# Filler matmuls on both row halves of the array during the prologue's first score products

A Trainium2 kernel in raw Bass, reviewed for correctness before it was run.

## The reference

~~~python
import numpy as np
import jax
import jax.numpy as jnp
def _softmax(x, axis=-1):
    return jax.nn.softmax(x, axis=axis)
def _gelu(x):
    return jax.nn.gelu(x, approximate=True)
def _silu(x):
    return jax.nn.silu(x)
def _sigmoid(x):
    return jax.nn.sigmoid(x)
def _layernorm(x, axis=-1, eps=1e-05):
    m = jnp.mean(x, axis=axis, keepdims=True)
    v = jnp.var(x, axis=axis, keepdims=True)
    return (x - m) / jnp.sqrt(v + eps)
def _scatter_add(tgt, idx, src, axis=0):
    return tgt.at[idx].add(src)
def _segment_sum(src, seg, n):
    return jax.ops.segment_sum(src, seg, n)
kernel_name = 'mk_xattn_ffn_d1_seqx_r4_b64dce'
def setup_inputs(seed: int=0):
    np.random.seed(seed)
    _w = jnp.asarray
    def _rec_inputs():
        import jax
        import jax.numpy as jnp
        _rk = jax.random.key(seed)
        x = -0.0002928 + 1 * jax.random.normal(jax.random.fold_in(_rk, 1), (8, 512, 256), jnp.float32)
        _lenS = 512 - jax.random.randint(jax.random.fold_in(_rk, 7), (8,), 0, max(1, 512 // 4) + 1, jnp.int32)
        _lenS2 = 512 - jax.random.randint(jax.random.fold_in(_rk, 8), (8,), 0, max(1, 512 // 4) + 1, jnp.int32)
        _ctx_1024P = jax.random.normal(jax.random.fold_in(_rk, 11), (8, 16, 256), jnp.float32)
        _ctx_1024c = jax.random.dirichlet(jax.random.fold_in(_rk, 511), 0.3 * jnp.ones((16,), jnp.float32), (8, 512))
        _ctx_1024t = jnp.einsum('bsk,bkd->bsd', _ctx_1024c, _ctx_1024P)
        _ctx_1024t = _ctx_1024t * jax.lax.rsqrt(jnp.mean(jnp.square(_ctx_1024t)) + 1e-12) * 0.953939
        ctx_1024 = -1.39393e-06 + 0.999914 * (_ctx_1024t + 0.3 * jax.random.normal(jax.random.fold_in(_rk, 611), (8, 512, 256), jnp.float32))
        return (x, ctx_1024)
    x, ctx_1024 = _rec_inputs()
    def _L0_xattn_setup():
        import jax, jax.numpy as jnp
        import numpy as np
        import math
        NUM_HEADS = 16
        SIZE = 256
        HEAD_SIZE = SIZE // NUM_HEADS
        B, S = (2, 512)
        def _split_heads(x):
            b, s, _ = x.shape
            return x.reshape(b, s, NUM_HEADS, HEAD_SIZE).transpose(0, 2, 1, 3)
        key = jax.random.key(seed)
        ks = jax.random.split(key, 11)
        sc = 1.0 / math.sqrt(SIZE)
        inp = {'q': jax.random.normal(ks[0], (B, S, SIZE), dtype=jnp.float32), 'k': jax.random.normal(ks[1], (B, S, SIZE), dtype=jnp.float32), 'v': jax.random.normal(ks[2], (B, S, SIZE), dtype=jnp.float32), 'Wq': jax.random.normal(ks[3], (SIZE, SIZE), dtype=jnp.float32) * sc, 'bq': jax.random.normal(ks[4], (SIZE,), dtype=jnp.float32) * sc, 'Wk': jax.random.normal(ks[5], (SIZE, SIZE), dtype=jnp.float32) * sc, 'bk': jax.random.normal(ks[6], (SIZE,), dtype=jnp.float32) * sc, 'Wv': jax.random.normal(ks[7], (SIZE, SIZE), dtype=jnp.float32) * sc, 'bv': jax.random.normal(ks[8], (SIZE,), dtype=jnp.float32) * sc, 'Wo': jax.random.normal(ks[9], (SIZE, SIZE), dtype=jnp.float32) * sc, 'bo': jax.random.normal(ks[10], (SIZE,), dtype=jnp.float32) * sc}
        return inp
    _L0_xattn_all = _L0_xattn_setup()
    _L0_xattn_in = {k: v for k, v in _L0_xattn_all.items() if k in ('Wq', 'bq', 'Wk', 'bk', 'Wv', 'bv', 'Wo', 'bo')}
    del _L0_xattn_all
    def _L0_ffn_setup():
        import jax, jax.numpy as jnp
        import numpy as np
        NUM_GEMMS = 8
        HIDDEN = 256
        INTER = 1024
        key = jax.random.key(seed)
        k_x, k_w1, k_b1, k_w2, k_b2 = jax.random.split(key, 5)
        x = jax.random.normal(k_x, (8, 512, HIDDEN), dtype=jnp.float32)
        s1 = 1.0 / np.sqrt(HIDDEN)
        s2 = 1.0 / np.sqrt(INTER)
        W1 = jax.random.uniform(k_w1, (NUM_GEMMS, INTER, HIDDEN), jnp.float32, -s1, s1)
        b1 = jax.random.uniform(k_b1, (NUM_GEMMS, INTER), jnp.float32, -s1, s1)
        W2 = jax.random.uniform(k_w2, (NUM_GEMMS, HIDDEN, INTER), jnp.float32, -s2, s2)
        b2 = jax.random.uniform(k_b2, (NUM_GEMMS, HIDDEN), jnp.float32, -s2, s2)
        return {'x': x, 'W1': W1, 'b1': b1, 'W2': W2, 'b2': b2}
    _L0_ffn_all = _L0_ffn_setup()
    _L0_ffn_in = {k: v for k, v in _L0_ffn_all.items() if k in ('W1', 'b1', 'W2', 'b2')}
    del _L0_ffn_all
    return {'x': x, 'ctx_1024': ctx_1024, 'L0_xattn_Wq': _L0_xattn_in['Wq'], 'L0_xattn_bq': _L0_xattn_in['bq'], 'L0_xattn_Wk': _L0_xattn_in['Wk'], 'L0_xattn_bk': _L0_xattn_in['bk'], 'L0_xattn_Wv': _L0_xattn_in['Wv'], 'L0_xattn_bv': _L0_xattn_in['bv'], 'L0_xattn_Wo': _L0_xattn_in['Wo'], 'L0_xattn_bo': _L0_xattn_in['bo'], 'L0_ffn_W1': _L0_ffn_in['W1'], 'L0_ffn_b1': _L0_ffn_in['b1'], 'L0_ffn_W2': _L0_ffn_in['W2'], 'L0_ffn_b2': _L0_ffn_in['b2']}
def reference(x, ctx_1024, L0_xattn_Wq, L0_xattn_bq, L0_xattn_Wk, L0_xattn_bk, L0_xattn_Wv, L0_xattn_bv, L0_xattn_Wo, L0_xattn_bo, L0_ffn_W1, L0_ffn_b1, L0_ffn_W2, L0_ffn_b2):
    import jax
    import jax.numpy as jnp
    def _L0_xattn_ref(q, k, v, Wq, bq, Wk, bk, Wv, bv, Wo, bo):
        import jax, jax.numpy as jnp
        import numpy as np
        import math
        NUM_HEADS = 16
        SIZE = 256
        HEAD_SIZE = SIZE // NUM_HEADS
        B, S = (2, 512)
        def _split_heads(x):
            b, s, _ = x.shape
            return x.reshape(b, s, NUM_HEADS, HEAD_SIZE).transpose(0, 2, 1, 3)
        qh = _split_heads(q @ Wq.T + bq) / math.sqrt(HEAD_SIZE)
        kh = _split_heads(k @ Wk.T + bk)
        vh = _split_heads(v @ Wv.T + bv)
        scores = jnp.einsum('bhqd,bhkd->bhqk', qh, kh)
        attn = jax.nn.softmax(scores, axis=-1)
        ctx = jnp.einsum('bhqk,bhkd->bhqd', attn, vh)
        ctx = ctx.transpose(0, 2, 1, 3).reshape(q.shape[0], -1, SIZE)
        return ctx @ Wo.T + bo
    def _L0_ffn_ref(x, W1, b1, W2, b2):
        import jax, jax.numpy as jnp
        import numpy as np
        NUM_GEMMS = 8
        HIDDEN = 256
        INTER = 1024
        orig_shape = x.shape
        token_num = int(np.prod(orig_shape[:-1]))
        m = token_num // NUM_GEMMS
        xg = x.reshape(NUM_GEMMS, m, HIDDEN)
        h1 = jnp.einsum('gmh,goh->gmo', xg, W1) + b1[:, None, :]
        h2 = jnp.einsum('gmo,gho->gmh', h1, W2) + b2[:, None, :]
        return h2.reshape(orig_shape)
    x = x + _L0_xattn_ref(_layernorm(x, axis=-1), ctx_1024, ctx_1024, L0_xattn_Wq, L0_xattn_bq, L0_xattn_Wk, L0_xattn_bk, L0_xattn_Wv, L0_xattn_bv, L0_xattn_Wo, L0_xattn_bo)
    x = x + _L0_ffn_ref(_layernorm(x, axis=-1), L0_ffn_W1, L0_ffn_b1, L0_ffn_W2, L0_ffn_b2)
    return x
_drawn_inputs = setup_inputs
def setup_inputs(seed=0):
    import zlib
    import numpy as np
    out = dict(_drawn_inputs(seed))
    spreads = {}
    factors = {'L0_xattn_bq': 4.595, 'L0_xattn_bk': 8.0, 'L0_ffn_b1': 3.302, 'L0_ffn_b2': 3.791}
    for name, (base, spread) in spreads.items():
        noise = np.random.default_rng([zlib.crc32(name.encode()), seed]).standard_normal(out[name].shape)
        drawn = base * np.exp(spread * noise) if base else spread * noise
        out[name] = jnp.asarray(drawn.astype(out[name].dtype))
    for name, factor in factors.items():
        out[name] = (out[name] * factor).astype(out[name].dtype)
    return out
~~~

## The kernel before

This version passed the check below.

Parts that the change does not touch are left out, as marked.

~~~python
from contextlib import ExitStack
import concourse.bass as bass
from concourse import mybir
F32 = mybir.dt.float32
F32R = mybir.dt.float32r
ALU = mybir.AluOpType
ACT = mybir.ActivationFunctionType
AX = mybir.AxisListType
P = 128
B = 8
S = 512
D = 256
H = 16
HD = D // H
INTER = 1024
C = S // P
F = D // P
OC = INTER // P
QUADS = H // 4
UNITS = QUADS * 16
LEAD = 28
FIRST_LEAD = 26
EPS = 1e-5
SCALE = float(HD) ** -0.5
SLOTS = ((0, 0), (1, 0), (0, 1))
HALF = 64
KN, KS = HALF - 1, HALF
PAIRS = H // 2
LAST = B - 1
B2_STEPS = 11
WQ, WK, WV, WO = range(4)
SPLITS = ((0, 0), (1, 0), (0, 1))
ST_HEADS = ((0, 0), (0, 1), (1, 0), (1, 1))
NAT_HEADS = ((0, 1), (0, 0), (1, 1), (1, 0))
STACKS = 2 * len(SLOTS) * 16
FIRST_ORDER = ((1, 0), (1, 1), (0, 0), (0, 1))
QK_ORDER = ((1, 0), (0, 0), (1, 1), (0, 1))
FIRST_BANKS = (0, 1, 5, 6)
FIRST_XT_BANKS = (3, 4)
FIRST_V_BANKS = (2, 7)
CHAIN = (("qk", 0), ("qk", 1), ("qk", 2), ("qk", 3), ("wo", 0), ("wo", 1), ("v", 0), ("v", 1))
LINKS = len(CHAIN)
CHAIN_BANKS = (2, 0, 1, 2, 0, 1, 2, 0)
QK_BANKS, WO_BANKS, V_BANKS = CHAIN_BANKS[:4], CHAIN_BANKS[4:6], CHAIN_BANKS[6:]
YT_BANKS = (1, 2)
Z_BANKS = (1, 2)
W21_BANKS = (0, 1)
MAXT_BANKS = (2, 1, 2, 0)
CHAIN_UNITS = ((2, 2, 3, 3, 4, 4), (5, 6, 7, 7, 7, 8), (10, 10, 11, 11, 11, 12), (14, 15, 15, 15, 15, 15), (18, 19, 19, 19, 19, 20), (21, 22, 22, 23, 24, 24), (27, 27, 27, 27, 28, 28), (29, 30, 30, 31, 31, 31), (34, 34, 35, 35, 36, 36))
YT_UNITS = (36, 36, 36, 36, 38, 38, 39, 39)
Z_UNITS = (43, 43, 43, 43, 47, 47, 47, 48)
W21_UNITS = (51, 51, 52, 52, 52, 53, 55, 55, 59, 59, 60, 63, 63, 63, 63, 66)
LAST_W21_UNITS = (50, 50, 51, 52, 55, 55, 55, 57, 60, 60, 60, 61, 61, 62, 63, 63)
MAXT_UNITS = ((54, 55), (6, 7), (23, 24), (39, 40))
PV_AT = 1
ODD_AT = (35, 1)
JOIN_AT = (37, 2)
EVEN_AT = (19, 49)
MASK_AT = (29, 60)
HI_AT = (8, 13, 17, 20)
LO_AT = (9, 15, 19, 21)
W21_HI_AT = 2
W21_LO_AT = 3
ATTN_AT = (51, 15)
NORM_AT = 33
YT_HI_AT = 39
YT_LO_AT = 40
X_SPLIT_AT = 47
CTX_SPLIT_AT = 45
STATS_AT = 13
INVERT_AT = (43, 7)
MAX_AT = (57, 9, 24, 43)
Y_AT = (25, 28)
V_AT = (33, 36)
OUT_AT = (49, 53)
LAST_ST = 44
LAST_WO_BANKS = (4, 5, 6, 2)
LAST_SUMS_BANK, LAST_INV_BANK = 3, 7
LAST_YT_BANKS = (4, 5)
LAST_Z_BANKS = (0, 1, 3, 7)
LAST_WARM_BANK = 3
def xattn_ffn(nc, x, xT, ctxT, wqT, bq, wkT, bk, wvT, bv, woT, bo, w1, b1, w2T, b2, out):
    with ExitStack() as stack:
        def sb(name, shape, dt=F32):
            return stack.enter_context(nc.sbuf_tensor(name, shape, dt))
        def pb(name):
            return stack.enter_context(nc.psum_tensor(name, [P, S], F32))
        def sem(name):
            return stack.enter_context(nc.semaphore(name))
        ident = sb("ident", [P, P])
        ones = sb("ones", [P, P])
        pick = sb("pick", [P, 4, 2])
        half_lo = sb("half_lo", [P, 1])
# ... lines 94 to 145 left out
        inv_dram = nc.dram_tensor("inv_dram", (4, 2, S), F32, kind="Internal").ap()
        ln_dram = nc.dram_tensor("ln_dram", (2, S), F32, kind="Internal").ap()
# ... lines 148 to 258 left out
        CONSTS_QK = 4 * 16
        CONSTS = 4 * 16
# ... lines 261 to 267 left out
        def turns(eng, turn):
            turn(0, False, True, True)
            turn(1, True, True, True)
            with eng.Fori(2, B - 2) as b:
                turn(b, True, True, True)
            turn(B - 2, True, True, False)
            turn(B - 1, True, False, False)
        block = stack.enter_context(nc.Block())
        @block.sync
        def _(sp):
# ... lines 278 to 309 left out
            def stack_quad(b, g, order=QK_ORDER):
                wait_apart(sp, st_done, UNITS * (b - 1) + 16 * g + 16)
                rows = slice(64 * (g % 2), 64 * (g % 2) + 64)
                for which, dst in ((1, ks), (0, qs)):
                    wait_apart(sp, lo_ready, 4 * b + order.index((which, g // 2)) + 1)
                    for s, halves in enumerate(SLOTS):
                        src = (hi, lo)[halves[which]]
                        sp.dma_start(dst[s:P:4, 2 * g:2 * g + 2, :].bitcast(F32),
                                     src[rows, which, g // 2, :].bitcast(F32)).then_inc(stacked[g], 16)
            def store_max(b, g):
                wait_apart(sp, max_ready, 4 * b + g + 1)
                wait_apart(sp, st_done, UNITS * (b - 1) + 16 * g + 16)
                dst = qs[KN:P:HALF, 2 * g:2 * g + 2, :].bitcast(F32)
                sp.dma_start(dst.rearrange("a h (c t) -> a (h c) t", c=C),
                             max_hi[:, :].bitcast(F32)).then_inc(max_rows, 16)
            def store_out(b, half):
                wait_apart(sp, out_ready, 2 * b + half + 1)
                sp.dma_start(out[b].rearrange("(c p) d -> p c d", p=P)[:, 2 * half:2 * half + 2, :],
                             y[:, 2 * half:2 * half + 2, :]).then_inc(stored, 16)
            def gather_sums(b, pair):
                n = 2 * b + pair
                wait_apart(sp, even_out, n + 1)
                wait_apart(sp, odd_copied, n + 1)
                wait_apart(sp, recip_ready, n)
                sp.dma_start(sums[0:64, :], even_sum[16:P:32, :]).then_inc(sums_in, 16)
                sp.dma_start(sums[64:P, :], odd_sum[0:P:32, :]).then_inc(sums_in, 16)
            def save_inverse(b, pair):
                n = 2 * b + pair
                wait_apart(sp, recip_ready, n + 1)
                wait_apart(sp, inv_ready, 16 * n)
                for t in range(2):
                    sp.dma_start(inv_dram[:, t, :].rearrange("j (k i) -> j k i", i=32),
                                 inv_small[64 * t:64 * t + 64, :]).then_inc(inv_saved, 16)
            def spread_inverse(b, pair):
                n = 2 * b + pair
                wait_apart(sp, inv_saved, 32 * n + 32)
                wait_apart(sp, attn_ready, n)
                sp.dma_start(inv_sum[:, :],
                             inv_dram.rearrange("j t s -> (j t) s").unsqueeze(1).to_broadcast([8, HD, S]))\
                    .then_inc(inv_ready, 16)
            def turn(b, post, prep, load):
                if post:
                    stack_quad(b, 3)
                    gather_sums(b - 1, 1)
                if load:
                    load_x(b + 2)
                if post:
                    save_inverse(b - 1, 1)
                store_max(b, 1)
                if post:
                    spread_inverse(b - 1, 1)
                if load:
                    load_xT(b + 2)
                if prep:
                    stack_quad(b + 1, 0)
                if load:
                    save_ln(b + 2)
                    spread_ln(b + 2)
                if post:
                    load_ffn(b, 0)
                store_max(b, 2)
                if post:
                    load_ffn(b, 1)
                    load_bias(b)
                if prep:
                    stack_quad(b + 1, 1)
                gather_sums(b, 0)
                if load:
                    load_ctx(b + 2)
                save_inverse(b, 0)
                store_max(b, 3)
                spread_inverse(b, 0)
                if prep:
                    stack_quad(b + 1, 2)
                if post:
                    store_out(b - 1, 0)
                    store_out(b - 1, 1)
                if prep:
                    store_max(b + 1, 0)
                load_y(b)
            def load_w(which, src, done):
                sp.dma_start(w_in[:, which], src.rearrange("(f p) d -> p f d", p=P)).then_inc(done, 16)
            sp.dma_start(x_in[:, :, :], x[0].rearrange("(c p) d -> p c d", p=P)).then_inc(x_loaded, 16)
            load_ctx(0)
            load_w(WK, wkT, const_qk)
            sp.dma_start(bqk[:, 1, :], bk).then_inc(const_qk, 16)
            load_w(WQ, wqT, const_qk)
            sp.dma_start(bq_in[:, :], bq).then_inc(const_qk, 16)
            load_w(WV, wvT, const_in)
            sp.dma_start(bv_all[:, 0, :], bv.partition_broadcast(P)).then_inc(const_in, 16)
            sp.dma_start(bo_all[:, :], bo.partition_broadcast(P)).then_inc(const_in, 16)
            load_w(WO, woT, const_in)
            load_xT(1)
            sp.wait_ge(dve_set, 3)
            sp.dma_start(ks[KN:P:HALF, :, :].bitcast(F32), ones[0:64, :]).then_inc(ones_in, 16)
            sp.wait_ge(norm_ready[0], 4)
            load_x(1)
            sp.wait_ge(rows_set, 1)
            for g in range(QUADS):
                if g == 3:
                    load_ctx(1)
                    store_max(0, 0)
                stack_quad(0, g, FIRST_ORDER)
                if g == 1:
                    save_ln(1)
                    spread_ln(1)
            load_ffn(0, 0)
            load_ffn(0, 1)
            load_bias(0)
            turns(sp, turn)
            store_out(LAST, 0)
            store_out(LAST, 1)
            sp.wait_ge(stored, 32 * B)
        @block.tensor
        def _(pe):
            mm = nc.tensor.matmul
            def rows(t):
                return slice(HALF * t, HALF * t + HALF)
            def stay_warm(n, bank):
                for _ in range(n):
                    mm(misc[bank][:, 0:P], ones[:, :], ident[:, :], start=True, stop=True)
            def nat(b, n, bank=None):
                g, c, (jj, jp) = n // 16, n % 16 // 4, NAT_HEADS[n % 4]
                own = slice(HALF * jp, HALF * jp + KN)
                if n % 16 == 0:
                    wait(pe, stacked[g], STACKS * (b + 1))
                wait(pe, max_done, UNITS * b + n - (1 if bank is None else 2))
                mm((nat_of(n) if bank is None else bank)[:, :], qs[own, 2 * g + jj, c * P:(c + 1) * P],
                   ks[own, 2 * g + jj, :], start=True, stop=True).then_inc(nat_done, 1)
            def st(b, u, prep):
                g, kc, (jj, jp) = u // 16, u % 16 // 4, ST_HEADS[u % 4]
                if u % 16 == 0:
                    wait(pe, max_rows, 16 * (4 * b + g + 1))
                if not prep and u == LAST_ST + 2:
                    wait(pe, max_done, UNITS * B)
                wait(pe, exp_done, UNITS * b + u - (3 if not prep and u >= LAST_ST + 2 else 1))
                mm(st_of(u, prep)[:, :], ks[rows(jp), 2 * g + jj, kc * P:(kc + 1) * P], qs[rows(jp), 2 * g + jj, :],
                   start=True, stop=True).then_inc(st_done, 1)
            def pv(b, n):
                g, kc = n // 4, n % 4
                if kc == 0:
                    wait(pe, v_stacked, 4 * b + g + 1)
                    pair = 2 * b + g // 2
                    if g % 2:
                        wait(pe, even_out, pair + 1)
                    else:
                        wait(pe, odd_copied, pair)
                wait(pe, exp_done, UNITS * b + 4 * n + 4)
                for j in range(4):
                    last = mm(pv_bank[32 * j:32 * j + 32, :], vs[:, kc, 4 * g + j, :],
                              probs[n % 2][:, j, :], start=(kc == 0), stop=(kc == 3),
                              tile_position=(0, 32 * j), skip_group_check=True)
                last.then_inc(pv_done, 1)
            def product(dst, left, right, start=True, stop=True):
                for n, (i, j) in enumerate(SPLITS):
                    last = mm(dst, left[i], right[j], start=start and n == 0, stop=stop and n == 2)
                return last
            def halves(pair, *index):
                return [t[index] for t in pair]
            ALL = slice(None)
            def transposeT(bank, f):
                for c in range(C):
                    last = nc.tensor.transpose(misc[bank][:, c * P:(c + 1) * P],
                                               normed[:, c, f * P:(f + 1) * P], ident[:, :])
                return last
            def first_qk(i, bank):
                which, m = FIRST_ORDER[i]
                src, w = ((xT_hi, xT_lo), WQ) if which == 0 else ((ctx_hi, ctx_lo), WK)
                for f in range(F):
                    last = product(misc[bank][:, :], halves((w_hi, w_lo), ALL, w, f, slice(m * P, (m + 1) * P)),
                                   halves(src, ALL, f, ALL), start=(f == 0), stop=(f == F - 1))
                last.then_inc(qk_first, 1)
            def first_v(c, bank):
                for f in range(F):
                    last = product(misc[bank][:, (c % 2) * D:(c % 2 + 1) * D],
                                   halves((ctx_hi, ctx_lo), ALL, f, slice(c * P, (c + 1) * P)),
                                   halves((w_hi, w_lo), ALL, WV, f, ALL), start=(f == 0), stop=(f == F - 1))
                return last
            def wo_part(dst, c, f):
                return product(dst, halves((attnT_hi, attnT_lo), ALL, f, slice(c * P, (c + 1) * P)),
                               halves((w_hi, w_lo), ALL, WO, f, ALL), start=(f == 0), stop=(f == F - 1))
            def z_part(dst, c, f, start):
                return product(dst, halves((normedT_hi, normedT_lo), ALL, f, slice(c * P, (c + 1) * P)),
                               halves((w21_hi, w21_lo), ALL, f, ALL), start=start, stop=(f == F - 1))
            def qk_product(i, t, n):
                which, m = QK_ORDER[i]
                src, w = ((xT_hi, xT_lo), WQ) if which == 0 else ((ctx_hi, ctx_lo), WK)
                f, (left, right) = n // 3, SPLITS[n % 3]
                last = mm(misc[QK_BANKS[i]][:, :], (w_hi, w_lo)[left][rows(t), w, f, m * P:(m + 1) * P],
                          src[right][rows(t), f, :], start=(t == 0 and n == 0), stop=(t == 1 and n == 5),
                          skip_group_check=True)
                if n == 5:
                    last.then_inc(qk_done if t else qk_half, 1)
            def half_product(bank, half, t, n, left, right, first=0):
                f, cc, (i, j) = n // 6, n // 3 % 2, SPLITS[n % 3]
                c = 2 * half + cc
                return mm(misc[bank][:, cc * D:(cc + 1) * D], left[i][rows(t), f, c * P:(c + 1) * P],
                          right[j][rows(t), f, :], start=(t == first and n == 0), stop=(t != first and n >= 9),
                          skip_group_check=True)
            def v_product(half, t, n):
                last = half_product(V_BANKS[half], half, t, n, (ctx_hi, ctx_lo), (w_hi[:, WV], w_lo[:, WV]))
                if n == 11:
                    last.then_inc(v_done if t else v_half, 1)
            def wo_product(half, t, n):
                last = half_product(WO_BANKS[half], half, t, n, (attnT_hi, attnT_lo), (w_hi[:, WO], w_lo[:, WO]))
                if n == 11:
                    last.then_inc(wo_done if t else wo_half, 1)
            def link_product(k, t, n, e, post, prep):
                kind, i = CHAIN[k]
                if kind == "qk" and prep and e == 0:
                    qk_product(i, t, n)
                if kind == "v" and prep:
                    v_product(i, t, 2 * n + e)
                if kind == "wo" and post:
                    wo_product(i, t, 2 * n + e)
            def link_begin(b, k, post, prep):
                if prep:
                    if k == 0:
                        wait(pe, ctx_ready, b + 2)
                        wait(pe, max_ready, 4 * b + 1)
                    if k == 1:
                        wait(pe, xT_ready, b + 1)
                        wait(pe, w21_ready, b)
                        wait(pe, b2_ready, b)
                    if k == 2:
                        wait(pe, max_ready, 4 * b + 2)
                    if k in (3, 4, 5):
                        wait(pe, lo_ready, 4 * (b + 1) + k - 2)
                    if k == 6:
                        wait(pe, lo_ready, 4 * (b + 1) + 4)
                        wait(pe, max_ready, 4 * b + 3)
                if post:
                    if k == 4:
                        wait(pe, attn_ready, 2 * b - 1)
                        wait(pe, w21_ready, b)
                        wait(pe, b2_ready, b)
                    if k == 5:
# ... lines 547 to 580 left out
            def yT_step(b, n):
# ... lines 582 to 584 left out
                for t in range(2):
                    f = t ^ phase
                    last = nc.tensor.transpose(misc[YT_BANKS[f]][:, c * P + HALF * t:c * P + HALF * t + HALF],
                                               normed[rows(t), c, f * P:(f + 1) * P], ident[rows(t), rows(t)])
                if c == C - 1:
                    last.then_inc(yT_done if phase else yT_half, 1)
            def maxT_half(b, g, t):
                if t:
                    wait_apart(pe, maxT_first, 4 * b + g)
                last = nc.tensor.transpose(misc[MAXT_BANKS[g]][:, HALF * t:HALF * t + HALF],
                                           neg_max[rows(t), g % 2, :], ident[rows(t), rows(t)])
                last.then_inc(maxT_done if t else maxT_first, 1)
            def w21_step(b, n, with_b2):
                phase, o = n // OC, n % OC
                if n == OC:
                    wait(pe, w21_half, b + 1)
                for t in range(2):
                    f = t ^ phase
                    last = mm(misc[W21_BANKS[f]][:, 0:D], w1_in[rows(t), o, f * P:(f + 1) * P], w2_in[rows(t), o, :],
                              start=(n == 0), stop=(n == 2 * OC - 1), skip_group_check=True)
                if o == OC - 1 and with_b2:
                    if phase == 0:
                        wait(pe, b2_part_ready, b + 1)
                    last = mm(misc[W21_BANKS[0]][:, D:2 * D], ones[rows(phase), :], b2_part[rows(phase), 0, :],
                              start=False, stop=(phase == 1), skip_group_check=True)
                if o == OC - 1:
                    last.then_inc(w21_done if phase else w21_half, 1)
            def w21_begin(b, post, prep):
                wait(pe, ffn_loaded, 96 * (b + 1))
                wait(pe, max_ready, 4 * b + 4)
                if prep:
                    wait(pe, lo_ready, 4 * (b + 1) + 3)
                    wait(pe, v_ready, 2 * (b + 1) + 2)
                if post:
                    wait(pe, out_ready, 2 * b - 1)
            def jobs(b, u, post, prep):
                for n, at in enumerate(W21_UNITS):
                    if post and at == UNITS + u:
                        w21_step(b - 1, n, True)
                for t, at in enumerate(MAXT_UNITS[1]):
                    if at == u:
                        if t == 0:
                            wait(pe, w21_ready, b)
                            wait_apart(pe, max_done, UNITS * b + 32)
                        maxT_half(b, 1, t)
                for k in range(LINKS + 1):
                    for n, at in enumerate(CHAIN_UNITS[k]):
                        if at == u:
                            chain_step(b, k, n, post, prep)
                for t, at in enumerate(MAXT_UNITS[2]):
                    if at == u:
                        if t == 0:
                            if prep:
                                wait(pe, lo_ready, 4 * (b + 1) + 4)
                            wait_apart(pe, max_done, UNITS * b + 48)
                        maxT_half(b, 2, t)
                for n, at in enumerate(YT_UNITS):
                    if post and at == u:
                        if n == 0:
                            wait(pe, y_ready, 2 * b)
                            wait(pe, max_ready, 4 * b + 3)
                            if prep:
                                wait(pe, v_ready, 2 * (b + 1) + 1)
                            wait_apart(pe, norm_ready[1], 4 * b)
                        yT_step(b - 1, n)
                for t, at in enumerate(MAXT_UNITS[3]):
                    if at == u:
                        if t == 0:
                            if prep:
                                wait(pe, v_ready, 2 * (b + 1) + 2)
                            if post:
                                wait(pe, y_ready, 2 * b - 1)
                            wait_apart(pe, max_done, UNITS * b + 64)
                        maxT_half(b, 3, t)
                for n, at in enumerate(Z_UNITS):
                    if post and at == u:
                        if n == 0:
                            wait(pe, yT_ready, 2 * b)
                            wait(pe, w21_ready, b)
                        z_step(b - 1, n)
                for n, at in enumerate(W21_UNITS if prep else LAST_W21_UNITS):
                    if at == u:
                        if n == 0:
                            w21_begin(b, post, prep)
                        w21_step(b, n, prep)
                for t, at in enumerate(MAXT_UNITS[0]):
                    if prep and at == u:
                        if t == 0:
                            wait(pe, v_ready, 2 * (b + 1) + 1)
                            if post:
                                wait(pe, out_ready, 2 * b)
                            wait_apart(pe, max_done, UNITS * (b + 1) + 16)
                        maxT_half(b + 1, 0, t)
            def turn(b, post, prep, load):
                for u in range(UNITS):
                    st(b, u, prep)
                    for row, n in nats_of(b, u, post, prep):
                        nat(row, n)
                    if u % 4 == PV_AT:
                        if u > 4:
                            pv(b, u // 4 - 1)
                        elif post:
                            pv(b - 1, 15)
                    jobs(b, u, post, prep)
            pe.wait_ge(pool_set, 3)
            pe.wait_ge(dve_set, 2)
            stay_warm(24, 7)
            pe.wait_ge(ctx_ready, 1)
            pe.wait_ge(w_ready, 1)
            first_qk(0, FIRST_BANKS[0])
            pe.wait_ge(norm_ready[0], 4)
            for f in range(F):
                transposeT(FIRST_XT_BANKS[f], f).then_inc(xT_done, 1)
            first_qk(1, FIRST_BANKS[1])
            pe.wait_ge(first_xT, 2)
            pe.wait_ge(w_ready, 2)
            for i in (2, 3):
                first_qk(i, FIRST_BANKS[i])
            pe.wait_ge(w_ready, 3)
            for c in range(C):
                last = first_v(c, FIRST_V_BANKS[c // 2])
                if c % 2:
                    last.then_inc(v_done, 1)
            pe.wait_ge(lo_ready, 4)
            pe.wait_ge(dve_set, 6)
            pe.wait_ge(v_ready, 2)
            for n in range(FIRST_LEAD):
                nat(0, n, first_nat_of(n))
                if n == 17:
                    wait(pe, max_done, 16)
                    nc.tensor.transpose(misc[0][:, 0:P], neg_max[:, 0, :], ident[:, :]).then_inc(maxT_done, 1)
            pe.wait_ge(rows_set, 2)
            pe.wait_ge(ones_in, 16)
            turns(pe, turn)
            pv(LAST, 15)
            pe.wait_ge(last_comb, 1)
            pe.wait_ge(exp_done, UNITS * B)
            for c in range(C):
                last = mm(misc[LAST_SUMS_BANK][:, 8 * c:8 * c + 8], odd_sum[:, c * P:(c + 1) * P],
                          pick[:, :, :].rearrange("p j t -> p (j t)"), start=True, stop=True)
            last.then_inc(last_sums, 1)
            pe.wait_ge(attn_ready, 2 * LAST + 1)
            pe.wait_ge(max_done, UNITS * B)
            pe.wait_ge(out_ready, 2 * LAST)
            for c in range(C):
                wo_part(misc[LAST_WO_BANKS[c]][:, 0:D], c, 0)
            pe.wait_ge(last_recip, 1)
            for c in range(C):
                last = mm(misc[LAST_INV_BANK][:, c * P:(c + 1) * P],
                          even_sum[:, c * P:(c + 1) * P], ident[:, :], start=True, stop=True)
            last.then_inc(last_inv, 1)
            pe.wait_ge(odd_out, 2 * B)
            stay_warm(10, LAST_WARM_BANK)
            pe.wait_ge(last_attn, 1)
            for c in range(C):
                wo_part(misc[LAST_WO_BANKS[c]][:, 0:D], c, 1).then_inc(last_wo, 1)
            pe.wait_ge(b2_part_ready, B)
            pe.wait_ge(w21_ready, B)
            for c in range(C):
                mm(misc[LAST_Z_BANKS[c]][:, 0:D], ones[:, :], b2_part[:, 0, :], start=True, stop=False)
            pe.wait_ge(last_y, C)
            stay_warm(15, LAST_YT_BANKS[0])
            pe.wait_ge(norm_ready[1], 4 * LAST + 1)
            pe.wait_ge(last_norm, 3)
            for f in range(F):
                transposeT(LAST_YT_BANKS[f], f).then_inc(yT_done, 1)
            stay_warm(6, 6)
            for c in range(C):
                for f in range(F):
                    if c == 0:
                        pe.wait_ge(yT_ready, 2 * LAST + f + 1)
                    last = z_part(misc[LAST_Z_BANKS[c]][:, 0:D], c, f, False)
                last.then_inc(last_z, 1)
        @block.scalar
        def _(act):
            def exp(b, u, prep):
                kc, j = u // 4, u % 4
                wait(act, st_done, UNITS * b + u + 1)
                if j == 0:
                    wait(act, pv_done, 16 * b + kc - 1)
                act.activation(probs[kc % 2][:, j, :], st_of(u, prep)[:, :], ACT.Exp).then_inc(exp_done, 1)
            def first_xT_copy(f):
                act.wait_ge(xT_done, f + 1)
                act.activation(xT_hi[:, f, :], misc[FIRST_XT_BANKS[f]][:, :], ACT.Copy).then_inc(first_xT_hi, 1)
            def yT_copy(b, f):
                wait(act, yT_done, b + 1)
                wait(act, z_done, b)
                act.activation(normedT_hi[:, f, :], misc[YT_BANKS[f]][:, :], ACT.Copy).then_inc(yT_hi, 1)
            def first_hi_half(i):
                which, m = FIRST_ORDER[i]
                act.wait_ge(qk_first, i + 1)
                act.activation(hi[:, which, m, :], misc[FIRST_BANKS[i]][:, :], ACT.Identity,
                               bias=bqk[:, which, m:m + 1]).then_inc(hi_ready, 1)
            def hi_half(b, i):
                which, m = QK_ORDER[i]
                wait(act, qk_done, 4 * (b - 1) + i + 1)
                for g in (2 * m, 2 * m + 1):
                    wait(act, stacked[g], STACKS * b)
                act.activation(hi[:, which, m, :], misc[QK_BANKS[i]][:, :], ACT.Identity,
                               bias=bqk[:, which, m:m + 1]).then_inc(hi_ready, 1)
            def even_quad(b, pair):
                n = 2 * b + pair
                wait(act, pv_done, 16 * b + 8 * pair + 4)
                wait(act, sums_in, 32 * n)
                act.activation(even_sum[:, :], pv_bank[:, :], ACT.Copy).then_inc(even_out, 1)
            def mask_even(b, pair):
                n = 2 * b + pair
                wait(act, even_out, n + 1)
                wait(act, odd_out, n)
                act.activation(even_ctx[:, :], even_sum[:, :], ACT.Copy,
                               scale=half_lo[:, 0:1]).then_inc(even_masked, 1)
            def odd_quad(b, pair):
                n = 2 * b + pair
                wait(act, pv_done, 16 * b + 8 * pair + 8)
                wait(act, sums_in, 32 * n)
                wait(act, odd_out, n)
                act.activation(odd_sum[:, :], pv_bank[:, :], ACT.Copy).then_inc(odd_copied, 1)
            def normalise(which, b, src, c0, c1):
                wait(act, rstd_ready[which], b + 1)
                for c in range(c0, c1):
                    act.activation(normed[:, c, :], src[:, c, :], ACT.Identity, bias=shift[which][:, c:c + 1],
                                   scale=rstd[which][:, c:c + 1]).then_inc(norm_ready[which], 1)
            def b2_copy(b):
                wait(act, w21_done, b + 1)
                wait(act, yb_ready, b)
                act.activation(b2_all[:, :], misc[W21_BANKS[0]][:, D:2 * D], ACT.Copy).then_inc(b2_ready, 1)
            def w21_copy(b, f):
                wait(act, w21_done, b + 1)
                wait(act, z_done, b)
                act.activation(w21_hi[:, f, :], misc[W21_BANKS[f]][:, 0:D], ACT.Copy).then_inc(w21_hi_ready, 1)
            def ctx_split(b):
                wait(act, ctx_loaded, 16 * (b + 1))
                wait(act, v_done, 2 * b)
                wait(act, qk_done, 4 * (b - 1))
                act.activation(ctx_hi[:, :, :], ctx_in[:, :, :], ACT.Copy).then_inc(ctx_hi_ready, 1)
            def x_split(b):
                wait(act, xn_ready, b)
                wait(act, qk_done, 4 * (b - 1))
                act.activation(xT_hi[:, :, :], xT_in[:, :, :], ACT.Copy).then_inc(xT_hi_ready, 1)
            def attn_split(b, pair):
                n = 2 * b + pair
                wait(act, divided, n + 1)
                wait(act, wo_done, 2 * b)
                act.activation(attnT_hi[:, pair, :], pair_ctx[:, :], ACT.Copy).then_inc(attn_hi_ready, 1)
            def turn(b, post, prep, load):
                for u in range(UNITS):
                    exp(b, u, prep)
# ... lines 832 to 901 left out
        def _(dve):
            def row_max(b, n, bank=None):
                g = n // 16
                wait(dve, nat_done, UNITS * b + n + 1)
                if n % 16 == 0:
                    wait(dve, maxT_done, 4 * b + g - 1)
                jj, jp = NAT_HEADS[n % 4]
                at = 8 * jp + 4 * jj + n % 16 // 4
                dve.tensor_reduce(neg_max[:, g % 2, at:at + 1], (nat_of(n) if bank is None else bank)[:, :], AX.X, ALU.max,
                                  negate=True).then_inc(max_done, 1)
            def max_halves(b, g):
                wait(dve, maxT_done, 4 * b + g + 1)
# ... lines 914 to 1033 left out
            dve.memset(neg_max[:, :, :], 0.0).then_inc(dve_set, 1)
            dve.memset(ones[:, :], 1.0).then_inc(dve_set, 1)
            dve.memset(ks[:, :, :].bitcast(F32), 0.0).then_inc(dve_set, 1)
            dve.wait_ge(pool_set, 3)
            halves = ident[:, :].rearrange("p (j h d) -> p h j d", j=4, h=2)
            dve.tensor_reduce(half_lo[:, :], halves[:, 0], AX.XY, ALU.add).then_inc(dve_set, 1)
            dve.tensor_reduce(half_hi[:, :], halves[:, 1], AX.XY, ALU.add).then_inc(dve_set, 1)
# ... lines 1041 to 1114 left out
        def _(pool):
# ... lines 1116 to 1197 left out
            def turn(b, post, prep, load):
# ... lines 1199 to 1219 left out
                add_bo(b)
            pool.memset(ident[:, :], 0.0).then_inc(pool_set, 1)
            pool.memset(neg_half[:, :], -0.5).then_inc(pool_set, 1)
            pool.wait_ge(pool_set, 1)
            pool.affine_select(out=ident[:, :], in_=ident[:, :], compare_op=ALU.not_equal, fill=1.0, base=0,
                               pattern=[[-1, P]], channel_multiplier=1).then_inc(pool_set, 1)
            pool.wait_ge(pool_set, 3)
# ... lines 1227 to 1241 left out
def kernel(**inputs):
# ... lines 1243 to 1269 left out
    args = [nc.dram_tensor(k, v.shape, mybir.dt.from_np(v.dtype), kind="ExternalInput").ap()
            for k, v in arrays.items()]
    args.append(nc.dram_tensor("out", (B, S, D), F32, kind="ExternalOutput").ap())
# ... lines 1273 to 1276 left out
~~~

## The change

The prologue issues 26 natural-order score products paced by the Vector engine's row maxima, so the tensor array has idle gaps before the main loop starts. The change fills those gaps with small 64-row matmuls of `ones` against `ident`, three after each product and twelve more after the loop. The array clock should then already be warm when `turns` begins. Each row half writes its own bank, `misc[0]` or `misc[1]`, and nothing reads the results.

~~~diff
--- before.py
+++ after.py
@@ -427,8 +427,10 @@
                 return slice(HALF * t, HALF * t + HALF)
             def stay_warm(n, bank):
                 for _ in range(n):
                     mm(misc[bank][:, 0:P], ones[:, :], ident[:, :], start=True, stop=True)
+            def warm_half(t):
+                mm(misc[t][:, 0:P], ones[rows(t), :], ident[rows(t), :], start=True, stop=True)
             def nat(b, n, bank=None):
                 g, c, (jj, jp) = n // 16, n % 16 // 4, NAT_HEADS[n % 4]
                 own = slice(HALF * jp, HALF * jp + KN)
                 if n % 16 == 0:
@@ -709,11 +711,17 @@
             pe.wait_ge(dve_set, 6)
             pe.wait_ge(v_ready, 2)
             for n in range(FIRST_LEAD):
                 nat(0, n, first_nat_of(n))
+                warm_half(1 - NAT_HEADS[n % 4][1])
+                warm_half(0)
+                warm_half(1)
                 if n == 17:
                     wait(pe, max_done, 16)
                     nc.tensor.transpose(misc[0][:, 0:P], neg_max[:, 0, :], ident[:, :]).then_inc(maxT_done, 1)
+            for _ in range(6):
+                warm_half(0)
+                warm_half(1)
             pe.wait_ge(rows_set, 2)
             pe.wait_ge(ones_in, 16)
             turns(pe, turn)
             pv(LAST, 15)
~~~

## The check

The check is the build for the chip, then a run in the instruction-level simulator with its race detector on. The run must end, and the outputs must be finite and agree with the reference within bounds. The ways it can end:

A. it passes
B. a data race: two accesses to the same memory (SBUF, PSUM or DRAM) that nothing orders, a PSUM bank conflict among them
C. a semaphore race: a wait that different increments can meet, or an increment or clear that is not ordered with a wait and can change what the wait sees
D. deadlock or hang: instructions wait on each other for ever, whether the build finds the cycle, the simulator stops, or the run times out
E. NaN or inf turns up in an output or on the way
F. wrong values: finite, but they differ from the reference by more than the check allows
G. a read of memory that was never written or still holds another tile's data, or an access out of bounds
H. the build refuses the kernel: no space, an operand or instruction that the hardware rules do not allow, or a check of the builder such as low-precision accumulation
I. the chip stops the program with an error

## The review, before the run

The change adds only PE matmuls, with no semaphore increment and no wait. It writes columns 0:128 of `misc[0]` and `misc[1]`, on all 128 partitions, and can break only what uses those two banks.

**Operands.** `ones` and `ident` are F32 and complete before use, by `pe.wait_ge(dve_set, 2)` and `pe.wait_ge(pool_set, 3)`. `stay_warm` already uses the same pair. Slices at partitions 0 and 64 with K=64 are legal row tiles, and the output is 128 columns. Safe.

**Row tiles against each other.** Half 0 goes to `misc[0]` and half 1 to `misc[1]`, so two fillers from different row tiles never share a bank. Safe.

**Earlier users of banks 0 and 1.** `FIRST_BANKS = (0, 1, 5, 6)` puts the first two projections there. `pe.wait_ge(lo_ready, 4)` stands before the loop, so the hi and lo copies of all four are finished. Safe.

**Counts.** No semaphore changes, so no wait can become unreachable and no new increment can satisfy one. Deadlock and semaphore races are not affected.

**`misc[0]` after n == 17.** This is the doubtful place. In that trip PE runs `nc.tensor.transpose(misc[0][:, 0:P], neg_max[:, 0, :], ident[:, :]).then_inc(maxT_done, 1)`. The transposed maxima of quad 0 sit in exactly the columns the fillers write. The consumer is on the Vector engine. Its code is not shown, but a correct earlier version must read the result from `misc[0]`. That read begins after the transpose.

PE then enters trip 18. `nat(0, 18, ...)` waits `max_done` for 0 + 18 - 2 = 16. The n == 17 branch already waited for 16, so PE does not stop. `NAT_HEADS[2]` is (1, 1), so `warm_half(1 - 1)` is `warm_half(0)`: a write of `misc[0][:, 0:P]`. `warm_half(0)` follows again in the same trip.

Nothing in that stretch waits on `max_ready` or on any other signal that the Vector read is over. Trip 19 asks for only 17 row maxima and trip 20 for 18. Later trips might be ordered behind the read by the Vector engine's program order, but trip 18 cannot be. Over n = 18..25 there are twelve writes of `misc[0]`, and the six closing rounds add six more.

In the old code the next PE writer of bank 0 came in the main loop, after link 0's `wait(pe, max_ready, 4 * b + 1)`. That ordering protected the bank and the fillers bypass it. The Trainium skill's PSUM page says a TensorE write and a VectorE read on the same bank and quadrant must be guarded by a semaphore, and that the hardware does not arbitrate. Here even the addresses coincide.

**Bank 1 and the first product banks.** `first_nat_of` is not shown. If it used `misc[0]` or `misc[1]`, a filler would also overwrite scores before `row_max` reads them, which is the same class of fault.

**Values.** If the overwrite wins, the half-0 product leaves 1 in columns 0–63 and 0 in columns 64–127. These replace the negated maxima as the shift per query. Softmax ignores a shift that is constant over the keys, and these scores look moderate, so the output could still agree. A value comparison is therefore a weak detector; the race detector is the strong one. NaN or inf would need an overflow in exp, which looks unlikely.

**Main loop.** Later PE groups in banks 0 and 1 open with `start=True`, so the leftover filler contents do no harm.

The least trusted place is the unguarded `warm_half(0)` in the trips after n == 17, against the Vector read of the transposed maxima.

A 4%, B 90%, C 1%, D 1%, E 0.5%, F 2.5%, G 0.5%, H 0.3%, I 0.2%.

Forecast: B

## The result

The version failed with a data race.

~~~text
PsumBankConflict: PSUM bank conflict (core 0): DVE READ(misc0) and the earlier PE WRITE(misc0) both use PSUM bank 5, partitions 0-31, and nothing orders them: the earlier instruction is PE instruction #160 and engine DVE is only synchronized with PE instructions through #154. Two engines may not access one 2048-byte PSUM bank within the same 32-partition quadrant at the same time, reads included and whether or not their bytes overlap (here partitions 0-127 on PE and 0-15 on DVE): the bank is one single-ported RAM per partition and the hardware does not arbitrate. On trn2 the NEFF runs to completion and NRT reports TRAINIUM_NC_ERROR_TYPE_PSUM_COLLISION (NRT_EXEC_COMPLETED_WITH_ERR, code 1004), a colliding read can return corrupted data and a colliding Activation or DVE write is mostly dropped; measured for every pairing of a PE write, an Activation read or write and a DVE read or write in one block, clean across quadrants and across banks. Order the two with a semaphore wait, or put them on different banks. (neuron-cc's scheduler fences such pairs, in a pass concourse does not run; Tile serializes the accesses to each PSUM bank.)
Prior Instruction I-865 :  PE Matmult out=[dt.float32@misc0_set:[[512, 128], [1, 128]]] in=[dt.float32@ident_set:[[128, 64], [1, 128]], dt.float32@ones_set:[[128, 64], [1, 128]]] start_tensor_calc=True stop_tensor_calc=True tile_size=(64, 128) tile_position=(0, 0) 
Current Instruction I-5628 : DVE TensorCopy wait:S[maxT_done]>=1 out=[dt.float32r@max_hi_set:[[128, 16], [1, 128]]] in=[dt.float32@misc0_set:[[512, 16], [1, 128]]]  update:S[max_ready]++1
~~~

## The repair

A later version passed the same check. Against the failing version:

~~~diff
--- before.py
+++ after.py
@@ -423,19 +423,19 @@
         @block.tensor
         def _(pe):
             mm = nc.tensor.matmul
             def rows(t):
                 return slice(HALF * t, HALF * t + HALF)
             def stay_warm(n, bank):
                 for _ in range(n):
                     mm(misc[bank][:, 0:P], ones[:, :], ident[:, :], start=True, stop=True)
             def warm_half(t):
-                mm(misc[t][:, 0:P], ones[rows(t), :], ident[rows(t), :], start=True, stop=True)
+                mm(misc[FIRST_XT_BANKS[t]][:, 0:P], ones[rows(t), :], ident[rows(t), :], start=True, stop=True)
             def nat(b, n, bank=None):
                 g, c, (jj, jp) = n // 16, n % 16 // 4, NAT_HEADS[n % 4]
                 own = slice(HALF * jp, HALF * jp + KN)
                 if n % 16 == 0:
                     wait(pe, stacked[g], STACKS * (b + 1))
                 wait(pe, max_done, UNITS * b + n - (1 if bank is None else 2))
                 mm((nat_of(n) if bank is None else bank)[:, :], qs[own, 2 * g + jj, c * P:(c + 1) * P],
                    ks[own, 2 * g + jj, :], start=True, stop=True).then_inc(nat_done, 1)
             def st(b, u, prep):
~~~

## Why

**The fault.** In the trip with `n == 17`, PE puts the transposed maxima into `misc[0]`:

`nc.tensor.transpose(misc[0][:, 0:P], neg_max[:, 0, :], ident[:, :]).then_inc(maxT_done, 1)`

The Vector engine copies them from there to `max_hi` once `maxT_done` is raised. The tool prints this reader as `DVE TensorCopy wait:S[maxT_done]>=1`.

The added `warm_half(0)` calls go on writing `misc[0][:, 0:P]` in the trips that follow. They raise no semaphore and wait for none, so the bank is reused while its reader is still pending.

**Counting to the message.** Count only matmuls and transposes on PE, from 1.
- `stay_warm(24, 7)` gives 24.
- The four `first_qk` calls give 6 each, 24 together.
- The two `transposeT` calls give 4 each, 8 together.
- The four `first_v` calls give 6 each, 24 together.

That is 80 before the loop. Each trip adds one `nat` and three fillers, so trips 0 to 16 end at 148. Trip 17 is 149 to 152, and the transpose is 153.

In trip 18, `nat` is 154, two `warm_half(0)` are 155 and 156, and `warm_half(1)` is 157. In trip 19, `nat` is 158, `NAT_HEADS[3]` is `(1, 0)` so the first filler is `warm_half(1)` at 159, and `warm_half(0)` is 160.

Number 160 matches the printed `tile_size=(64, 128) tile_position=(0, 0)` on `misc0_set`. Number 154 is the product that raises `nat_done` to 19, which `row_max(0, 18)` waits for. So the Vector engine had apparently passed that wait before the copy. The tool does not print its numbering rule, but both numbers land where they should.

**Why neither side orders the other.** On the Vector side, `maxT_done` covers PE through the transpose and `nat_done` through 154. Nothing there covers a filler after 154. On the PE side, trip 18 waits for `max_done` 16 and trip 19 for 17, that is for row maxima up to index 16. By the count above, the copy comes after `row_max(0, 18)`. None of the printed waits between the transpose and that filler waits for `max_ready`, which the copy raises. The fillers at 155 and 156 are in the same position as 160.

**What the data would become.** The half-0 filler sums 64 rows of `ones` against `ident`, giving 1 in columns 0 to 63 and 0 in the rest. If it lands first, the copy takes these instead of the negated maxima.

**The repair.** One line changes. `misc[t]` becomes `misc[FIRST_XT_BANKS[t]]`, which is `misc[3]` for half 0 and `misc[4]` for half 1. The half-0 move removes the fault: after the transpose, no filler touches the maxima. It is a cure, since the writer has left the bank.

The earlier contents of `misc[3]` and `misc[4]` appear to be consumed before the loop, behind `pe.wait_ge(first_xT, 2)`; the code that raises `first_xT` is not printed. The passing run shows that no other user of these banks conflicts.

Half 1 moves from `misc[1]` to `misc[4]` by the same expression. No message concerns `misc[1]`, and the printed prologue has no reader of it after `lo_ready`. That half appears to play no part in the failure.

**Not settled.** The run stopped at the conflict, so it does not show whether the outputs would have left the bounds. Whether moving half 0 alone would pass is not run.

## On a chip

Yes, if the two accesses coincide. The Trainium skill's PSUM page says a TensorE write and a VectorE read on one bank and quadrant at once are not arbitrated: the run ends with `PSUM_COLLISION` (status 1004) and the colliding read can return wrong data. Even without a coincidence in time, the code lets the filler replace the maxima before the copy; whether the output would then change is not shown: the run stopped at the conflict, and a replacement that is constant over the keys of each query may cancel in the softmax.

## The review in hindsight

The review named the cause and chose the right letter. The deciding step was to follow `misc[0]` past the one-off transpose. It worked out that "`nat(0, 18, ...)` waits `max_done` for 0 + 18 - 2 = 16", which the branch had already waited for. It then used `NAT_HEADS[2]` to show that the next filler writes `misc[0]`, and noted that "Nothing in that stretch waits on `max_ready`".

It also saw that in the old code the next PE writer of bank 0 came after the main loop's `max_ready` wait, which the fillers bypass.

It placed the danger in trip 18, while the write that the tool names counts out to trip 19; trip 18's fillers are equally unordered, so this is no error. Its side suspicion about bank 1 and `first_nat_of` was left open, and the run neither used nor needed it.

## What to carry to other kernels

A filler whose result nobody reads still writes a bank, so its destination must hold nothing that a reader still needs, for every trip in which the filler runs. When writes are added to a loop, look for one-off producers inside it, such as a transpose under `if n == 17`, and ask which wait proves that their reader has finished. A semaphore on the producer tells the reader when to start; it does not hold back the next writer. Check PSUM by bank and 32-partition quadrant, with reads included.
